# A change to a kernel

A Trainium2 kernel in raw Bass. Each change is traced through the code before it is run; then its result is given, and at the end why.

## The inputs

From the reference program:

~~~python
kernel_name = 'mk_cond_seq_d1_seqx_r4_e78fef'
_drawn_inputs = setup_inputs
def setup_inputs(seed: int=0):
    np.random.seed(seed)
    _w = jnp.asarray
    def _rec_inputs():
        import jax
        import jax.numpy as jnp
        _rk = jax.random.key(seed)
        x = -0.0002928 + 1 * jax.random.normal(jax.random.fold_in(_rk, 1), (32, 64, 256), jnp.float32)
        _lenS = 64 - jax.random.randint(jax.random.fold_in(_rk, 7), (32,), 0, max(1, 64 // 4) + 1, jnp.int32)
        _lenS2 = 64 - jax.random.randint(jax.random.fold_in(_rk, 8), (32,), 0, max(1, 64 // 4) + 1, jnp.int32)
        itok_B_0_7 = jax.random.randint(jax.random.fold_in(_rk, 11), (32,), 0, 8, jnp.int32)
        return (x, itok_B_0_7)
    x, itok_B_0_7 = _rec_inputs()
    def _L0_cond_setup():
        import jax, jax.numpy as jnp
        import numpy as np
        E, H, I = (8, 256, 1024)
        B, S = (4, 256)
        LN_EPS = 1e-12
        key = jax.random.key(seed)
        ks = jax.random.split(key, 8)
        x = jax.random.normal(ks[0], (B, S, H), dtype=jnp.float32)
        expert_idx = jax.random.randint(ks[1], (B,), 0, E, dtype=jnp.int64)
        Wi = jax.random.normal(ks[2], (E, H, I), dtype=jnp.float32) * 0.02
        bi = jnp.zeros((E, I), dtype=jnp.float32)
        Wo = jax.random.normal(ks[3], (E, I, H), dtype=jnp.float32) * 0.02
        bo = jnp.zeros((E, H), dtype=jnp.float32)
        gamma = jnp.ones((E, H), dtype=jnp.float32)
        beta = jnp.zeros((E, H), dtype=jnp.float32)
        return {'input_tensor': x, 'expert_idx': expert_idx, 'Wi': Wi, 'bi': bi, 'Wo': Wo, 'bo': bo, 'gamma': gamma, 'beta': beta}
    _L0_cond_all = _L0_cond_setup()
    _L0_cond_in = {k: v for k, v in _L0_cond_all.items() if k in ('Wi', 'bi', 'Wo', 'bo', 'gamma', 'beta')}
    del _L0_cond_all
    return {'x': x, 'itok_B_0_7': itok_B_0_7, 'L0_cond_Wi': _L0_cond_in['Wi'], 'L0_cond_bi': _L0_cond_in['bi'], 'L0_cond_Wo': _L0_cond_in['Wo'], 'L0_cond_bo': _L0_cond_in['bo'], 'L0_cond_gamma': _L0_cond_in['gamma'], 'L0_cond_beta': _L0_cond_in['beta']}
def setup_inputs(seed=0):
    import zlib
    import numpy as np
    out = dict(_drawn_inputs(seed))
    spreads = {'L0_cond_bi': (0.0, 0.1),
     'L0_cond_bo': (0.0, 0.1),
     'L0_cond_gamma': (1.0, 0.2),
     'L0_cond_beta': (0.0, 0.1)}
    factors = {}
    for name, (base, spread) in spreads.items():
        noise = np.random.default_rng([zlib.crc32(name.encode()), seed]).standard_normal(out[name].shape)
        drawn = base * np.exp(spread * noise) if base else spread * noise
        out[name] = jnp.asarray(drawn.astype(out[name].dtype))
    for name, factor in factors.items():
        out[name] = (out[name] * factor).astype(out[name].dtype)
    return out
~~~

## The kernel

This version passes the check below. Lines that stand in the diff are not repeated here, as marked.

~~~python
from contextlib import ExitStack
import concourse.bass as bass
from concourse import mybir
FP32 = mybir.dt.float32
FP32R = mybir.dt.float32r
I32 = mybir.dt.int32
ALU = mybir.AluOpType
ACT = mybir.ActivationFunctionType
P = 128
LN_EPS = 1e-12
# ... lines 11 to 34 stand in the diff
            return ctx.enter_context(nc.sbuf_tensor(name, shape, dt))
        def pb(name, shape, dt=FP32):
# ... lines 37 to 52 stand in the diff
        gamma_bc = sb("gamma_bc", [P, E, H])
        beta_bc = sb("beta_bc", [P, E, H])
        ident = sb("ident", [P, P])
        r = sb("r", [P, H])
        centred = sb("centred", [P, H])
        stats = sb("stats", [P, 6])
        meanvar = sb("meanvar", [P, 2])
        var_eps = sb("var_eps", [P, 1])
        minus_half = sb("minus_half", [P, 1])
        rstd = sb("rstd", [P, 1])
        scratch = sb("scratch", [P, 1])
# ... lines 64 to 103 stand in the diff
        ranked = sem("ranked")
        permuted = sem("permuted")
        table_ready = sem("table_ready")
# ... lines 107 to 112 stand in the diff
        h_hi_done = sem("h_hi_done")
        h_lo_done = sem("h_lo_done")
        h_used = sem("h_used")
        x_biased = sem("x_biased")
        sums_free = sem("sums_free")
        ln_step = sem("ln_step")
        var_ready = sem("var_ready")
        rstd_ready = sem("rstd_ready")
        y_ready = sem("y_ready")
# ... lines 122 to 128 stand in the diff
            eng.dma_start(wo_in[:, e % 2, :, :], Wo[e, :, :].rearrange("(c p) n -> p c n", p=P)).then_inc(wo_loaded[e % 2], 16)
        def load_rows(eng, dst, src, e0, e1, done):
            eng.dma_start(dst[:, e0:e1, :].rearrange("p e h -> p (e h)"),
                          src[e0:e1, :].rearrange("e h -> (e h)").partition_broadcast(P)).then_inc(done, 16)
# ... lines 133 to 208 stand in the diff
                begin = stop
                if e + 2 < E:
                    load_wi(sp, e + 2)
# ... lines 212 to 226 stand in the diff
            nc.gpsimd.memset(ones[:, :], 1.0).then_inc(const_step, 1)
            nc.gpsimd.memset(ident[:, :], 0.0).then_inc(const_step, 1)
            nc.gpsimd.memset(minus_half[:, :], -0.5).then_inc(const_step, 1)
            pool.wait_ge(const_step, 6)
            nc.gpsimd.affine_select(out=before[:, :], in_=ones[:, :], compare_op=ALU.is_gt, fill=0.0, base=0,
                                    pattern=[[1, B]], channel_multiplier=-1).then_inc(const_step, 1)
# ... lines 233 to 292 stand in the diff
            for e in range(E):
                begin = ends_of[e - 1] if e else 0
# ... lines 295 to 300 stand in the diff
                    act.nop()
                with act.Else():
                    act.nop()
# ... lines 304 to 315 stand in the diff
            def chain(ins):
                steps[0] += 1
                ins.then_inc(sort_step, 1)
                dve.wait_ge(sort_step, steps[0])
            dve.wait_ge(idx_loaded, 16)
# ... lines 321 to 473 stand in the diff
                    with pe.If(last_begin < begin):
                        second_product(n, e - 1)
                    with pe.Else():
                        pe.nop()
            for e in range(E):
# ... lines 479 to 488 stand in the diff
                            second_product_of_last_expert(j, e)
                            pe.nop()
                    pe.nop()
                with pe.Else():
                    second_product_of_last_expert(begin, e)
                    pe.nop()
            last_begin, begin = begin, end
            second_product_of_last_expert(begin, E)
INPUTS = ["x", "itok_B_0_7", "L0_cond_Wi", "L0_cond_bi", "L0_cond_Wo", "L0_cond_bo", "L0_cond_gamma", "L0_cond_beta"]
def kernel(**inputs):
    import numpy as np
    import concourse.bacc as bacc
    from concourse.bass_utils import run_bass_kernel_spmd
    nc = bacc.Bacc("TRN2", target_bir_lowering=False, num_devices=1)
    arrays, args = {}, []
    for name in INPUTS:
        a = np.ascontiguousarray(inputs[name])
        arrays[name + "_dram"] = a
        args.append(nc.dram_tensor(name + "_dram", a.shape, mybir.dt.from_np(a.dtype), kind="ExternalInput").ap())
    y = nc.dram_tensor("y_dram", inputs["x"].shape, FP32, kind="ExternalOutput").ap()
    expert_ffn(nc, *args, y)
    result = run_bass_kernel_spmd(nc, [arrays], core_ids=[0])
    return result.results[0]["y_dram"]
~~~

## The check

Each version is built for the chip and then run in the instruction-level simulator with its race detector on. The run must end, and the outputs must be finite and agree with the reference within bounds. A version can fail by a data race, a semaphore race, a deadlock, NaN or inf, wrong values, a read of memory that it has not written, or a refusal by the build. The simulator fills memory that was never written with NaN and refuses most reads of bytes that still belong to an earlier tile. The race detector takes semaphore waits and drains, with what follows from them, as order. Queue order serves between TensorE's matmuls and transposes, except in the row-tile case below; on another engine it does not order a compute instruction's write after an earlier compute instruction's read, whatever the distance. It also counts as data races, when nothing orders them, two engines on one PSUM bank and 32-partition quadrant, reads included; two matmuls from different row tiles of one tiling mode into one bank and quadrant; and two Pool instructions in which different Q7 cores both read or both write the same 16 partitions, the cores being counted from each operand's start partition. A wait on an engine's compute instruction covers its earlier compute instructions. Most reads of SBUF or PSUM bytes last written under another tensor's name are refused, padding included.

## Change 1, to the kernel above

~~~diff
--- before.py
+++ after.py
@@ -11,24 +11,23 @@
 def expert_ffn(nc, x, idx, Wi, bi, Wo, bo, gamma, beta, out):
     B, S, H = x.shape
     E, _, I = Wi.shape
-    PAIR = P // S
+    TILE = P // S
+    QUAD = 2 * TILE
+    N = QUAD * S
     HC, IC = H // P, I // P
-    MAX_BLOCKS = (B + E) // PAIR
-    TILES = MAX_BLOCKS + 2
-    SLOTS_X = TILES * PAIR
-    PEELED = 4
-    OWN = 2
+    MAX_BLOCKS = (B + (QUAD - 1) * E) // QUAD
+    BLOCKS = MAX_BLOCKS + 1
+    STORE_LAG = 4
+    WARM_UP = 12
     PIECES = 4
-    PER = IC // PIECES
-    STORE_LAG = 6
-    WARM_UP = 12
+    PER = 2 * IC // PIECES
     LN_STEPS = 4
-    assert PAIR == 2
+    assert TILE == 2
     T_BEGIN, T_END, T_WORD = 0, E, 2 * E
     SECOND = B
-    VALID = B * B
-    EXPERT = 2 * VALID
-    T_ALL = T_WORD + TILES
+    THERE = (B * B, 2 * B * B)
+    EXPERT = 4 * B * B
+    T_ALL = T_WORD + 2 * BLOCKS
     ctx = ExitStack()
     with ctx:
         def sb(name, shape, dt=FP32):
@@ -37,16 +36,19 @@
             return ctx.enter_context(nc.psum_tensor(name, shape, dt))
         def sem(name):
             return ctx.enter_context(nc.semaphore(name))
-        wi = sb("wi", [P, E, HC, I])
+        wi_in = sb("wi_in", [P, 2, HC, I])
+        wi_hi = sb("wi_hi", [P, 2, HC, I], FP32R)
+        wi_lo = sb("wi_lo", [P, 2, HC, I], FP32R)
         wo_in = sb("wo_in", [P, 2, IC, H])
         wo_hi = sb("wo_hi", [P, 2, IC, H], FP32R)
         wo_lo = sb("wo_lo", [P, 2, IC, H], FP32R)
-        x_in = sb("x_in", [P, 2 + OWN, H])
-        xs = sb("xs", [P, TILES + 1, H])
-        xT = sb("xT", [P, 2, HC, P])
-        h = sb("h", [P, IC, P])
-        h_hi = sb("h_hi", [P, IC, P], FP32R)
-        h_lo = sb("h_lo", [P, IC, P], FP32R)
+        x_in = sb("x_in", [P, 2, 2, H])
+        xs = sb("xs", [P, BLOCKS + 1, 2, H])
+        xT_hi = sb("xT_hi", [P, HC, N], FP32R)
+        xT_lo = sb("xT_lo", [P, HC, N], FP32R)
+        h = sb("h", [P, IC, N])
+        h_hi = sb("h_hi", [P, IC, N], FP32R)
+        h_lo = sb("h_lo", [P, IC, N], FP32R)
         biT = sb("biT", [P, E * IC])
         bi_rows = sb("bi_rows", [E * IC, P])
         bo_bc = sb("bo_bc", [P, E, H])
@@ -64,40 +66,46 @@
         idx_i = sb("idx_i", [B, 1], I32)
         idx_f = sb("idx_f", [B, 1])
         expert_iota = sb("expert_iota", [B, E])
-        slot_iota = sb("slot_iota", [B, SLOTS_X])
+        slot_iota = sb("slot_iota", [B, 2 * TILE * BLOCKS])
         sample_iota = sb("sample_iota", [B, 1])
         before = sb("before", [B, B])
         ones = sb("ones", [B, B])
         onehot = sb("onehot", [B, E])
-        pairs_i = sb("pairs_i", [B, E], I32)
-        halved_i = sb("halved_i", [B, E], I32)
+        padded_i = sb("padded_i", [B, E], I32)
+        blocks_i = sb("blocks_i", [B, E], I32)
         nblocks = sb("nblocks", [B, E])
         ends = sb("ends", [B, 2 * E])
         place = sb("place", [B, E])
         placed = sb("placed", [B, E])
         slot_of = sb("slot_of", [B, 1])
-        code = sb("code", [B, PAIR])
-        perm = sb("perm", [B, SLOTS_X])
+        code = sb("code", [B, TILE])
+        flagged = sb("flagged", [B, 1])
+        perm = sb("perm", [B, 2 * TILE * BLOCKS])
         table = sb("table", [1, T_ALL], I32)
         preact = pb("preact", [P, IC // 2, 512])
         sums_ps = pb("sums_ps", [P, 2, 512])
         xT_ps = pb("xT_ps", [P, 512])
         tab_ps = pb("tab_ps", [P, 512])
-        def xs_row(n):
-            return xs[:, bass.ds(n, 1), :].rearrange("p o h -> p (o h)")
-        def sums(n):
-            return sums_ps[:, bass.ds(n % 2, 1), 0:H].rearrange("p o h -> p (o h)")
+        def xs_rows(n, tile):
+            return xs[:, bass.ds(n, 1), tile, :].rearrange("p o h -> p (o h)")
+        def sums(tile):
+            return sums_ps[:, tile, 0:H]
         def preact_chunk(c):
-            return preact[:, c // 2, (c % 2) * P:(c % 2 + 1) * P]
+            return preact[:, c // 2, (c % 2) * N:(c % 2 + 1) * N]
+        def piece(part, i):
+            tile, half = i // 2, i % 2
+            return part[:, half * PER:(half + 1) * PER, tile * P:(tile + 1) * P]
         idx_loaded = sem("idx_loaded")
         bi_loaded = sem("bi_loaded")
         bo_loaded = sem("bo_loaded")
         rows_loaded = [sem(f"rows_loaded{e}") for e in range(0, E, 2)]
         wi_loaded = [sem(f"wi_loaded{e}") for e in range(E)]
         wo_loaded = [sem(f"wo_loaded{s}") for s in range(2)]
+        wi_hi_done = sem("wi_hi_done")
+        wi_lo_done = sem("wi_lo_done")
         wo_hi_done = sem("wo_hi_done")
         wo_lo_done = sem("wo_lo_done")
-        first_x_loaded = [sem(f"first_x_loaded{t}") for t in range(OWN)]
+        first_x_loaded = sem("first_x_loaded")
         x_loaded = sem("x_loaded")
         const_step = sem("const_step")
         sort_step = sem("sort_step")
@@ -107,6 +115,7 @@
         biT_ps_ready = sem("biT_ps_ready")
         biT_ready = sem("biT_ready")
         xT_ps_ready = sem("xT_ps_ready")
+        xT_hi_done = sem("xT_hi_done")
         xT_ready = sem("xT_ready")
         preact_ready = sem("preact_ready")
         gelu_done = sem("gelu_done")
@@ -122,7 +131,9 @@
         stored = sem("stored")
         block = ctx.enter_context(nc.Block())
         def load_wi(eng, e):
-            eng.dma_start(wi[:, e, :, :], Wi[e, :, :].rearrange("(k p) n -> p k n", p=P)).then_inc(wi_loaded[e], 16)
+            if e >= 2:
+                eng.wait_ge(wi_lo_done, e - 1)
+            eng.dma_start(wi_in[:, e % 2, :, :], Wi[e, :, :].rearrange("(k p) n -> p k n", p=P)).then_inc(wi_loaded[e], 16)
         def load_wo(eng, e):
             if e >= 2:
                 eng.wait_ge(wo_lo_done, e - 1)
@@ -133,76 +144,70 @@
         def load_gamma_beta(eng, e):
             load_rows(eng, gamma_bc, gamma, e, e + 2, rows_loaded[e // 2])
             load_rows(eng, beta_bc, beta, e, e + 2, rows_loaded[e // 2])
-        def own(t):
-            return isinstance(t, int) and t < OWN
-        def x_buffer(t):
-            return 2 + t if own(t) else t % 2
-        def x_rows(t):
-            if isinstance(t, int):
-                return x_in[:, x_buffer(t), :]
-            return x_in[:, bass.ds(x_buffer(t), 1), :].rearrange("p o h -> p (o h)")
-        def load_block(eng, k, halves=range(PAIR)):
-            t = k + 1
-            w = word(eng, t)
-            if not isinstance(k, int) or k >= OWN:
-                eng.wait_ge(x_loaded, k * (16 * PAIR))
-            if not isinstance(k, int) or k > OWN:
-                eng.wait_ge(x_biased, k)
-                eng.wait_ge(xT_ps_ready, k)
-            for half in halves:
-                eng.dma_start(x_rows(t)[half * S:(half + 1) * S, :],
-                              x[bass.ds(sample(w, half), 1), :, :].rearrange("o s h -> (o s) h")).then_inc(
-                                  first_x_loaded[t] if own(t) else x_loaded, 16)
-        def store_half(eng, n, half, b):
+        def is_first(t):
+            return isinstance(t, int) and t == 0
+        def x_tile(t, tile):
+            return x_in[:, 1 if is_first(t) else 0, tile, :]
+        def load_block(eng, t, tiles=(0, 1)):
+            if not isinstance(t, int):
+                eng.wait_ge(x_biased, t * 2)
+                eng.wait_ge(xT_ps_ready, t)
+            for tile in tiles:
+                w = word(eng, t, tile)
+                for half in range(TILE):
+                    eng.dma_start(x_tile(t, tile)[half * S:(half + 1) * S, :],
+                                  x[bass.ds(sample(w, half), 1), :, :].rearrange("o s h -> (o s) h")).then_inc(
+                                      first_x_loaded if is_first(t) else x_loaded, 16)
+        def store_half(eng, n, tile, half, b):
             eng.dma_start(out[bass.ds(b, 1), :, :].rearrange("o s h -> (o s) h"),
-                          xs_row(n)[half * S:(half + 1) * S, :]).then_inc(stored, 16)
+                          xs_rows(n, tile)[half * S:(half + 1) * S, :]).then_inc(stored, 16)
         def entry(eng, at, hi, lo=0):
             return eng.value_load(table[0:1, bass.ds(at, 1)], min_val=lo, max_val=hi)
         def all_blocks(eng):
-            return entry(eng, T_END + E - 1, MAX_BLOCKS, B // PAIR)
-        def word(eng, t, back=0):
-            return entry(eng, t + (T_WORD - back), E * EXPERT - 1)
+            return entry(eng, T_END + E - 1, MAX_BLOCKS, B // QUAD)
+        def word(eng, t, tile, back=0):
+            return entry(eng, t * 2 + (T_WORD + tile - 2 * back), E * EXPERT - 1)
         def sample(w, half):
             return w // SECOND % B if half else w % B
-        def second_there(w):
-            return w // VALID % 2 > 0
         def expert(eng, w):
             return eng.snap(w // EXPERT)
+        def store_tile(eng, n, tile, w):
+            for half in range(TILE):
+                with eng.If(w // THERE[half] % 2 > 0):
+                    store_half(eng, n, tile, half, sample(w, half))
+                with eng.Else():
+                    eng.nop()
         def store_block(eng, t):
-            w = word(eng, t, STORE_LAG)
-            eng.wait_ge(y_ready, t)
-            store_half(eng, t - (STORE_LAG - 1), 0, sample(w, 0))
-            with eng.If(second_there(w)):
-                store_half(eng, t - (STORE_LAG - 1), 1, sample(w, 1))
-            with eng.Else():
-                eng.nop()
+            words = [word(eng, t, tile, STORE_LAG) for tile in range(2)]
+            eng.wait_ge(y_ready, t * 2)
+            for tile in range(2):
+                store_tile(eng, t - (STORE_LAG - 1), tile, words[tile])
         @block.sync
         def _(sp):
             sp.dma_start(idx_i[:, :], idx.rearrange("(b o) -> b o", o=1)).then_inc(idx_loaded, 16)
             sp.dma_start(bi_rows[:, :], bi.rearrange("e (c p) -> (e c) p", p=P)).then_inc(bi_loaded, 16)
             sp.wait_ge(table_ready, 1)
-            for t in range(OWN + 1):
-                load_block(sp, t - 1, [0])
+            load_block(sp, 0, [0])
+            load_block(sp, 1, [0])
+            load_wi(sp, 1)
             load_rows(sp, bo_bc, bo, 0, E, bo_loaded)
             load_gamma_beta(sp, 0)
-            load_wi(sp, 1)
-            load_block(sp, 3 - 1)
             load_wo(sp, 1)
             blocks = all_blocks(sp)
             begin = 0
             for e in range(E):
                 end = entry(sp, T_END + e, MAX_BLOCKS)
                 stop = sp.snap(end + (end < blocks) + 1).with_bounds(min_val=1, max_val=MAX_BLOCKS + 1)
-                first = PEELED - 1
+                first = 2
                 if e > 0:
-                    first = sp.snap(begin + sum((begin < n) for n in range(1, PEELED)))
+                    first = sp.snap(begin + sum((begin < n) for n in range(1, 3)))
                 with sp.If(first < stop):
-                    with sp.Fori(first, stop) as k:
-                        with sp.If(k > STORE_LAG - 1):
-                            store_block(sp, k.with_bounds(min_val=STORE_LAG, max_val=MAX_BLOCKS))
+                    with sp.Fori(first, stop) as t:
+                        with sp.If(t > STORE_LAG - 1):
+                            store_block(sp, t.with_bounds(min_val=STORE_LAG, max_val=MAX_BLOCKS))
                         with sp.Else():
                             sp.nop()
-                        load_block(sp, k)
+                        load_block(sp, t)
                     sp.nop()
                 with sp.Else():
                     sp.nop()
@@ -212,15 +217,15 @@
                     load_wo(sp, e + 2)
             for more in range(1, STORE_LAG - 1):
                 store_block(sp, blocks + more)
-            w = word(sp, blocks, 1)
-            sp.wait_ge(y_ready, blocks + (STORE_LAG - 1))
-            store_half(sp, blocks, 0, sample(w, 0))
+            w = word(sp, blocks, 0, 1)
+            sp.wait_ge(y_ready, blocks * 2 + (2 * STORE_LAG - 3))
+            store_tile(sp, blocks, 0, w)
             sp.wait_ge(stored, 16 * B)
         @block.gpsimd
         def _(pool):
             nc.gpsimd.iota(expert_iota[:, :], [[1, E]], base=0, channel_multiplier=0,
                            allow_small_or_imprecise_dtypes=True).then_inc(const_step, 1)
-            nc.gpsimd.iota(slot_iota[:, :], [[1, SLOTS_X]], base=0, channel_multiplier=0,
+            nc.gpsimd.iota(slot_iota[:, :], [[1, 2 * TILE * BLOCKS]], base=0, channel_multiplier=0,
                            allow_small_or_imprecise_dtypes=True).then_inc(const_step, 1)
             nc.gpsimd.iota(sample_iota[:, :], [[0, 1]], base=0, channel_multiplier=1,
                            allow_small_or_imprecise_dtypes=True).then_inc(const_step, 1)
@@ -233,60 +238,87 @@
             nc.gpsimd.affine_select(out=ident[:, :], in_=ident[:, :], compare_op=ALU.not_equal, fill=1.0, base=0,
                                     pattern=[[-1, P]], channel_multiplier=1).then_inc(const_step, 1)
             pool.wait_ge(table_ready, 1)
-            def add_bo(t, loads=None):
-                e = expert(pool, word(pool, t))
-                if own(t):
-                    pool.wait_ge(first_x_loaded[t], 16 * PAIR)
+            def split_wo(e):
+                pool.wait_ge(wo_hi_done, e + 1)
+                nc.gpsimd.tensor_tensor(wo_lo[:, e % 2, :, :], wo_in[:, e % 2, :, :],
+                                        wo_hi[:, e % 2, :, :].bitcast(FP32), ALU.subtract).then_inc(wo_lo_done, 1)
+            def add_bo(t):
+                e = expert(pool, word(pool, t, 0))
+                if is_first(t):
+                    pool.wait_ge(first_x_loaded, 16 * QUAD)
                 else:
-                    pool.wait_ge(x_loaded, (loads + (OWN - 1)) * (16 * PAIR))
-                nc.gpsimd.tensor_tensor(xs_row(t + 1), x_rows(t),
-                                        bo_bc[:, bass.ds(e, 1), :].rearrange("p o h -> p (o h)"),
-                                        ALU.add).then_inc(x_biased, 1)
+                    pool.wait_ge(x_loaded, t * (16 * QUAD))
+                for tile in range(2):
+                    nc.gpsimd.tensor_tensor(xs_rows(t + 1, tile), x_tile(t, tile),
+                                            bo_bc[:, bass.ds(e, 1), :].rearrange("p o h -> p (o h)"),
+                                            ALU.add).then_inc(x_biased, 1)
+            def roots(n):
+                for tile in range(2):
+                    pool.wait_ge(var_ready, n * 2 + tile)
+                    nc.gpsimd.tensor_tensor(rstd[:, :], var_eps[:, :], minus_half[:, :],
+                                            ALU.pow).then_inc(rstd_ready, 1)
             blocks = all_blocks(pool)
+            ends_of = [entry(pool, T_END + e, MAX_BLOCKS) for e in range(E)]
+            split_wo(0)
             pool.wait_ge(bo_loaded, 16)
-            for t in range(OWN + 1):
-                add_bo(t, 1)
-            def root(n):
-                pool.wait_ge(var_ready, n)
-                nc.gpsimd.tensor_tensor(rstd[:, :], var_eps[:, :], minus_half[:, :], ALU.pow).then_inc(rstd_ready, 1)
-            with pool.Fori(1, blocks) as n:
-                add_bo(n + 2, n + 1)
-                root(n)
-            root(blocks)
+            add_bo(0)
+            add_bo(1)
+            for e in range(E):
+                begin = ends_of[e - 1] if e else 0
+                if e > 0:
+                    split_wo(e)
+                with pool.If(begin < ends_of[e]):
+                    with pool.Fori(begin, ends_of[e]) as j:
+                        with pool.If(j > 0):
+                            add_bo(j + 1)
+                            roots(j)
+                        with pool.Else():
+                            pool.nop()
+                    pool.nop()
+                with pool.Else():
+                    pool.nop()
+            roots(blocks)
         @block.scalar
         def _(act):
             load_wi(act, 0)
             load_wo(act, 0)
             act.sem_inc(gelu_done, IC)
-            act.sem_inc(h_used, IC)
+            act.sem_inc(h_used, 2 * IC)
+            act.sem_inc(preact_ready, IC)
+            act.sem_inc(var_ready, 1)
+            act.sem_inc(rstd_ready, 1)
             act.sem_inc(h_hi_done, PIECES)
             act.sem_inc(h_lo_done, PIECES)
-            act.sem_inc(y_ready, STORE_LAG - 1)
-            act.sem_inc(x_loaded, OWN * 16 * PAIR - 16 * PAIR)
+            act.sem_inc(y_ready, 2 * STORE_LAG - 2)
             act.wait_ge(const_step, 8)
             nc.scalar.activation(scratch[:, :], minus_half[:, :], ACT.Gelu)
             act.wait_ge(table_ready, 1)
-            for t in range(OWN + 1):
-                load_block(act, t - 1, [1])
+            load_block(act, 0, [1])
+            def split_wi(e):
+                act.wait_ge(wi_loaded[e], 16)
+                if e >= 2:
+                    act.wait_ge(preact_ready, ends_of[e - 2] * IC + IC)
+                nc.scalar.activation(wi_hi[:, e % 2, :, :], wi_in[:, e % 2, :, :], ACT.Copy).then_inc(wi_hi_done, 1)
             def split_wo(e):
                 act.wait_ge(wo_loaded[e % 2], 16 * (e // 2 + 1))
                 if e >= 2:
-                    act.wait_ge(h_used, ends_of[e - 2] * IC + IC)
+                    act.wait_ge(h_used, ends_of[e - 2] * (2 * IC) + 2 * IC)
                 nc.scalar.activation(wo_hi[:, e % 2, :, :], wo_in[:, e % 2, :, :], ACT.Copy).then_inc(wo_hi_done, 1)
             def gelu_block(j):
-                e = expert(act, word(act, j))
+                e = expert(act, word(act, j, 0))
                 for c in range(IC):
                     if c % 2 == 0:
-                        act.wait_ge(preact_ready, j * IC + (c + 2))
+                        act.wait_ge(preact_ready, j * IC + (IC + c + 2))
                     if c % PER == 0:
-                        act.wait_ge(h_lo_done, j * PIECES + (c // PER + 1))
+                        act.wait_ge(h_lo_done, j * PIECES + (PIECES // 2 + c // PER + 1))
                     nc.scalar.activation(h[:, c, :], preact_chunk(c), ACT.Gelu,
                                          bias=biT[:, bass.ds(e * IC + c, 1)]).then_inc(gelu_done, 1)
-                for m in range(PIECES):
-                    act.wait_ge(gelu_done, j * IC + (IC + (m + 1) * PER))
-                    act.wait_ge(h_used, j * IC + (m + 1) * PER)
-                    nc.scalar.activation(h_hi[:, m * PER:(m + 1) * PER, :], h[:, m * PER:(m + 1) * PER, :],
-                                         ACT.Copy).then_inc(h_hi_done, 1)
+                for i in range(PIECES):
+                    act.wait_ge(gelu_done, j * IC + (IC + (i % 2 + 1) * PER))
+                    act.wait_ge(h_used, j * (2 * IC) + (i + 1) * PER)
+                    nc.scalar.activation(piece(h_hi, i), piece(h, i), ACT.Copy).then_inc(h_hi_done, 1)
+            split_wi(0)
+            load_block(act, 1, [1])
             split_wo(0)
             act.wait_ge(biT_ready, 1)
             ends_of = []
@@ -295,6 +327,8 @@
                 ends_of.append(entry(act, T_END + e, MAX_BLOCKS))
                 if e > 0:
                     split_wo(e)
+                if e + 1 < E:
+                    split_wi(e + 1)
                 with act.If(begin < ends_of[e]):
                     with act.Fori(begin, ends_of[e]) as j:
                         gelu_block(j)
@@ -304,12 +338,9 @@
                 if e % 2 == 0 and e + 2 < E:
                     load_gamma_beta(act, e + 2)
             blocks = all_blocks(act)
-            w = word(act, blocks, 1)
-            with act.If(second_there(w)):
-                act.wait_ge(y_ready, blocks + (STORE_LAG - 1))
-                store_half(act, blocks, 1, sample(w, 1))
-            with act.Else():
-                act.nop()
+            w = word(act, blocks, 1, 1)
+            act.wait_ge(y_ready, blocks * 2 + (2 * STORE_LAG - 2))
+            store_tile(act, blocks, 1, w)
         @block.vector
         def _(dve):
             steps = [0]
@@ -321,153 +352,156 @@
             dve.wait_ge(const_step, 8)
             chain(nc.vector.tensor_copy(idx_f[:, :], idx_i[:, :]))
             chain(nc.vector.tensor_scalar(onehot[:, :], expert_iota[:, :], idx_f[:, 0:1], None, ALU.is_equal))
-            chain(nc.vector.scalar_tensor_tensor(code[:, 0:1], idx_f[:, :], float(EXPERT), sample_iota[:, :],
+            chain(nc.vector.tensor_scalar(flagged[:, :], sample_iota[:, :], float(THERE[0]), None, ALU.add))
+            chain(nc.vector.scalar_tensor_tensor(code[:, 0:1], idx_f[:, :], float(EXPERT), flagged[:, :],
                                                  ALU.mult, ALU.add))
-            chain(nc.vector.tensor_scalar(code[:, 1:2], sample_iota[:, :], float(SECOND), float(VALID),
+            chain(nc.vector.tensor_scalar(code[:, 1:2], sample_iota[:, :], float(SECOND), float(THERE[1]),
                                           ALU.mult, ALU.add))
             dve.wait_ge(ranked, 1)
-            chain(nc.vector.tensor_scalar(pairs_i[:, :], tab_ps[0:B, E:2 * E], float(PAIR - 1), None, ALU.add))
-            chain(nc.vector.tensor_scalar(halved_i[:, :], pairs_i[:, :], 1, None, ALU.logical_shift_right))
-            chain(nc.vector.tensor_copy(nblocks[:, :], halved_i[:, :]))
+            chain(nc.vector.tensor_scalar(padded_i[:, :], tab_ps[0:B, E:2 * E], float(QUAD - 1), None, ALU.add))
+            chain(nc.vector.tensor_scalar(blocks_i[:, :], padded_i[:, :], QUAD.bit_length() - 1, None, ALU.logical_shift_right))
+            chain(nc.vector.tensor_copy(nblocks[:, :], blocks_i[:, :]))
             chain(nc.vector.tensor_tensor_scan(ends[:, E:2 * E], ones[:, 0:E], nblocks[:, :], 0.0, ALU.mult, ALU.add))
             chain(nc.vector.tensor_tensor(ends[:, 0:E], ends[:, E:2 * E], nblocks[:, :], ALU.subtract))
-            chain(nc.vector.scalar_tensor_tensor(place[:, :], ends[:, 0:E], float(PAIR), tab_ps[0:B, 0:E],
+            chain(nc.vector.scalar_tensor_tensor(place[:, :], ends[:, 0:E], float(QUAD), tab_ps[0:B, 0:E],
                                                  ALU.mult, ALU.add))
             chain(nc.vector.scalar_tensor_tensor(placed[:, :], place[:, :], 1.0, onehot[:, :],
                                                  ALU.mult, ALU.mult, accum_out=slot_of[:, :]))
             chain(nc.vector.tensor_scalar(perm[:, :], slot_iota[:, :], slot_of[:, 0:1], None, ALU.is_equal))
             chain(nc.vector.tensor_copy(table[0:1, T_BEGIN:T_WORD], ends[0:1, :]))
             dve.wait_ge(permuted, 1)
-            nc.vector.tensor_copy(table[0:1, T_WORD:T_ALL], tab_ps[0:1, 2 * E:2 * E + TILES]).then_inc(table_ready, 1)
+            nc.vector.tensor_copy(table[0:1, T_WORD:T_ALL], tab_ps[0:1, 2 * E:2 * E + 2 * BLOCKS]).then_inc(table_ready, 1)
             dve.wait_ge(table_ready, 1)
             dve.wait_ge(biT_ps_ready, 1)
             nc.vector.tensor_copy(biT[:, :], tab_ps[:, 256:256 + E * IC]).then_inc(biT_ready, 1)
-            def copy_xT(t):
+            def split_xT(t):
                 dve.wait_ge(xT_ps_ready, t + 1)
-                nc.vector.tensor_copy(xT[:, bass.ds(t % 2, 1), :, :].rearrange("p o k n -> p (o k n)"),
-                                      xT_ps[:, 0:H]).then_inc(xT_ready, 1)
-            def layer_norm(n, e):
-                dve.wait_ge(x_biased, n)
-                dve.wait_ge(h_used, n * IC + IC)
-                row = xs_row(n)
-                nc.vector.tensor_tensor(r[:, :], sums(n), row, ALU.add).then_inc(sums_free, 1)
-                dve.wait_ge(sums_free, n + 2)
+                transposed = xT_ps[:, 0:HC * N].rearrange("p (k n) -> p k n", k=HC)
+                nc.vector.tensor_copy(xT_hi[:, :, :], transposed).then_inc(xT_hi_done, 1)
+                dve.wait_ge(xT_hi_done, t + 1)
+                nc.vector.tensor_tensor(xT_lo[:, :, :], transposed, xT_hi[:, :, :].bitcast(FP32),
+                                        ALU.subtract).then_inc(xT_ready, 1)
+            def layer_norm(n, tile, e):
+                q = n * 2 + tile
+                dve.wait_ge(x_biased, n * 2)
+                dve.wait_ge(h_used, q * IC + IC)
+                row = xs_rows(n, tile)
+                nc.vector.tensor_tensor(r[:, :], sums(tile), row, ALU.add).then_inc(sums_free, 1)
+                dve.wait_ge(sums_free, q + 2)
                 nc.vector.bn_stats(stats[:, :], r[:, :]).then_inc(ln_step, 1)
-                dve.wait_ge(ln_step, n * LN_STEPS + 1)
+                dve.wait_ge(ln_step, q * LN_STEPS + 1)
                 dve.sem_inc(ln_step, 1)
                 nc.vector.bn_aggr(meanvar[:, :], stats[:, :]).then_inc(ln_step, 1)
-                dve.wait_ge(ln_step, n * LN_STEPS + 3)
+                dve.wait_ge(ln_step, q * LN_STEPS + 3)
                 nc.vector.tensor_scalar(var_eps[:, :], meanvar[:, 1:2], LN_EPS, None, ALU.add).then_inc(var_ready, 1)
                 nc.vector.scalar_tensor_tensor(centred[:, :], r[:, :], meanvar[:, 0:1],
                                                gamma_bc[:, bass.ds(e, 1), :].rearrange("p o h -> p (o h)"),
                                                ALU.subtract, ALU.mult).then_inc(ln_step, 1)
-                dve.wait_ge(ln_step, n * LN_STEPS + 4)
-                dve.wait_ge(rstd_ready, n)
+                dve.wait_ge(ln_step, q * LN_STEPS + 4)
+                dve.wait_ge(rstd_ready, q)
                 nc.vector.scalar_tensor_tensor(row, centred[:, :], rstd[:, 0:1],
                                                beta_bc[:, bass.ds(e, 1), :].rearrange("p o h -> p (o h)"),
                                                ALU.mult, ALU.add).then_inc(y_ready, 1)
             blocks = all_blocks(dve)
-            very_last_expert = expert(dve, word(dve, blocks, 1))
+            very_last_expert = expert(dve, word(dve, blocks, 0, 1))
             ends_of = [entry(dve, T_END + e, MAX_BLOCKS) for e in range(E // 2)]
-            dve.sem_inc(sums_free, 2)
-            dve.sem_inc(ln_step, LN_STEPS)
-            def split_wo(e):
-                dve.wait_ge(wo_hi_done, e + 1)
-                nc.vector.tensor_tensor(wo_lo[:, e % 2, :, :], wo_in[:, e % 2, :, :],
-                                        wo_hi[:, e % 2, :, :].bitcast(FP32), ALU.subtract).then_inc(wo_lo_done, 1)
-            def split_h(j):
-                for m in range(PIECES):
-                    dve.wait_ge(h_hi_done, j * PIECES + (PIECES + m + 1))
-                    nc.vector.tensor_tensor(h_lo[:, m * PER:(m + 1) * PER, :], h[:, m * PER:(m + 1) * PER, :],
-                                            h_hi[:, m * PER:(m + 1) * PER, :].bitcast(FP32),
+            dve.sem_inc(sums_free, 3)
+            dve.sem_inc(ln_step, 2 * LN_STEPS)
+            def split_wi(e):
+                dve.wait_ge(wi_hi_done, e + 1)
+                nc.vector.tensor_tensor(wi_lo[:, e % 2, :, :], wi_in[:, e % 2, :, :],
+                                        wi_hi[:, e % 2, :, :].bitcast(FP32), ALU.subtract).then_inc(wi_lo_done, 1)
+            def split_h(j, pieces):
+                for i in pieces:
+                    dve.wait_ge(h_hi_done, j * PIECES + (PIECES + i + 1))
+                    nc.vector.tensor_tensor(piece(h_lo, i), piece(h, i), piece(h_hi, i).bitcast(FP32),
                                             ALU.subtract).then_inc(h_lo_done, 1)
-            for t in range(OWN):
-                copy_xT(t)
-            split_wo(0)
+            split_wi(0)
+            split_xT(0)
             ends_of += [entry(dve, T_END + e, MAX_BLOCKS) for e in range(E // 2, E)]
             for e in range(E):
                 begin, end = ends_of[e - 1] if e else 0, ends_of[e]
-                if e > 0:
-                    split_wo(e)
+                if e + 1 < E:
+                    split_wi(e + 1)
                 if e % 2 == 0:
                     dve.wait_ge(rows_loaded[e // 2], 16 * 2)
                 with dve.If(begin < end):
                     with dve.Fori(begin, end) as j:
-                        last_expert = expert(dve, word(dve, j, 1))
-                        copy_xT(j + 2)
-                        split_h(j)
+                        last_expert = expert(dve, word(dve, j, 0, 1))
+                        split_xT(j + 1)
+                        split_h(j, (0, 1))
                         with dve.If(j > 0):
-                            layer_norm(j, last_expert)
+                            layer_norm(j, 0, last_expert)
+                        with dve.Else():
+                            dve.nop()
+                        split_h(j, (2, 3))
+                        with dve.If(j > 0):
+                            layer_norm(j, 1, last_expert)
                         with dve.Else():
                             dve.nop()
                     dve.nop()
                 with dve.Else():
                     dve.nop()
-            layer_norm(blocks, very_last_expert)
+            for tile in range(2):
+                layer_norm(blocks, tile, very_last_expert)
         @block.tensor
         def _(pe):
             pe.wait_ge(const_step, 8)
             pe.wait_ge(sort_step, 2)
             nc.tensor.matmul(tab_ps[0:B, 0:E], before[:, :], onehot[:, :], start=True, stop=True)
             nc.tensor.matmul(tab_ps[0:B, E:2 * E], ones[:, :], onehot[:, :], start=True, stop=True).then_inc(ranked, 1)
-            pe.wait_ge(sort_step, 12)
-            for half in range(PAIR):
-                last = nc.tensor.matmul(tab_ps[0:1, 2 * E:2 * E + TILES], code[:, half:half + 1],
-                                        perm[:, :].rearrange("b (t s) -> b s t", s=PAIR)[:, half, :],
-                                        start=(half == 0), stop=(half == PAIR - 1))
+            pe.wait_ge(sort_step, 13)
+            for half in range(TILE):
+                last = nc.tensor.matmul(tab_ps[0:1, 2 * E:2 * E + 2 * BLOCKS], code[:, half:half + 1],
+                                        perm[:, :].rearrange("b (t s) -> b s t", s=TILE)[:, half, :],
+                                        start=(half == 0), stop=(half == TILE - 1))
             last.then_inc(permuted, 1)
             pe.wait_ge(bi_loaded, 16)
             pe.wait_ge(table_ready, 1)
             nc.tensor.transpose(tab_ps[:, 256:256 + E * IC], bi_rows[:, :],
                                 ident[0:E * IC, 0:E * IC]).then_inc(biT_ps_ready, 1)
             for _ in range(WARM_UP):
-                nc.tensor.matmul(preact_chunk(0), ident[:, :], ident[:, :], start=True, stop=True)
-            def transpose_from(buffer):
+                nc.tensor.matmul(preact[:, 0, 0:P], ident[:, :], ident[:, :], start=True, stop=True)
+            def transpose_x(t):
+                if is_first(t):
+                    pe.wait_ge(first_x_loaded, 16 * QUAD)
+                else:
+                    pe.wait_ge(x_loaded, t * (16 * QUAD))
+                    pe.wait_ge(xT_ready, t)
                 for k in range(HC):
-                    last = nc.tensor.transpose(xT_ps[:, k * P:(k + 1) * P],
-                                               x_in[:, buffer, k * P:(k + 1) * P], ident[:, :])
+                    for tile in range(2):
+                        at = k * N + tile * P
+                        last = nc.tensor.transpose(xT_ps[:, at:at + P], x_tile(t, tile)[:, k * P:(k + 1) * P],
+                                                   ident[:, :])
                 last.then_inc(xT_ps_ready, 1)
-            def transpose_x(t, loads=None):
-                if own(t):
-                    pe.wait_ge(first_x_loaded[t], 16 * PAIR)
-                else:
-                    pe.wait_ge(x_loaded, (loads + (OWN - 1)) * (16 * PAIR))
-                if not isinstance(t, int) or t > 0:
-                    pe.wait_ge(xT_ready, t)
-                if own(t):
-                    transpose_from(x_buffer(t))
-                else:
-                    with pe.If(t % 2 > 0):
-                        transpose_from(1)
-                    with pe.Else():
-                        transpose_from(0)
             def first_product(j, e):
                 pe.wait_ge(xT_ready, j + 1)
                 for c in range(IC):
                     if c % 2 == 0:
                         pe.wait_ge(gelu_done, j * IC + (c + 2))
                     for k in range(HC):
-                        last = nc.tensor.matmul(preact_chunk(c), wi[:, e, k, c * P:(c + 1) * P],
-                                                xT[:, bass.ds(j % 2, 1), k, :].rearrange("p o n -> p (o n)"),
-                                                start=(k == 0), stop=(k == HC - 1))
+                        for w, xT in ((wi_hi, xT_hi), (wi_hi, xT_lo), (wi_lo, xT_hi)):
+                            last = nc.tensor.matmul(preact_chunk(c), w[:, e % 2, k, c * P:(c + 1) * P], xT[:, k, :],
+                                                    start=(k == 0 and w is wi_hi and xT is xT_hi),
+                                                    stop=(k == HC - 1 and w is wi_lo))
                     last.then_inc(preact_ready, 1)
             def second_product(n, e):
-                into = sums(n)
-                pe.wait_ge(sums_free, n)
                 pe.wait_ge(wo_lo_done, e + 1)
-                for m in range(PIECES):
-                    chunks = range(m * PER, (m + 1) * PER)
-                    pe.wait_ge(h_hi_done, n * PIECES + (m + 1))
+                for i in range(PIECES):
+                    tile, half = i // 2, i % 2
+                    chunks = range(half * PER, (half + 1) * PER)
+                    if half == 0:
+                        pe.wait_ge(sums_free, n * 2 + tile)
+                    pe.wait_ge(h_hi_done, n * PIECES + (i + 1))
                     for c in chunks:
                         for w in (wo_hi, wo_lo):
-                            nc.tensor.matmul(into, h_hi[:, c, :], w[:, e % 2, c, :],
+                            nc.tensor.matmul(sums(tile), h_hi[:, c, tile * P:(tile + 1) * P], w[:, e % 2, c, :],
                                              start=(c == 0 and w is wo_hi), stop=False)
-                    pe.wait_ge(h_lo_done, n * PIECES + (m + 1))
+                    pe.wait_ge(h_lo_done, n * PIECES + (i + 1))
                     for c in chunks:
-                        nc.tensor.matmul(into, h_lo[:, c, :], wo_hi[:, e % 2, c, :],
+                        nc.tensor.matmul(sums(tile), h_lo[:, c, tile * P:(tile + 1) * P], wo_hi[:, e % 2, c, :],
                                          start=False, stop=(c == IC - 1)).then_inc(h_used, 1)
             transpose_x(0)
-            transpose_x(1)
             last_begin, begin, end = 0, 0, entry(pe, T_END, MAX_BLOCKS)
             def second_product_of_last_expert(n, e):
                 if e > 0:
@@ -479,10 +513,10 @@
                 if e > 0:
                     last_begin, begin, end = begin, end, entry(pe, T_END + e, MAX_BLOCKS)
                 with pe.If(begin < end):
-                    pe.wait_ge(wi_loaded[e], 16)
+                    pe.wait_ge(wi_lo_done, e + 1)
                     with pe.Fori(begin, end) as j:
                         first_product(j, e)
-                        transpose_x(j + 2, j + 1)
+                        transpose_x(j + 1)
                         with pe.If(j > begin):
                             second_product(j, e)
                         with pe.Else():
~~~

### Trace

1. Hunks in order.
- Constants: QUAD=4, N=256, MAX_BLOCKS=14, BLOCKS=15, STORE_LAG=4, PER=4, THERE=(1024, 2048), EXPERT=4096, T_ALL=46.
- Buffers: `wi_in/hi/lo` on two slots, `x_in` [P,2,2,H], `xs` 16 rows of 2 tiles, single-buffered `xT_hi/xT_lo`, wider `h*`, new `flagged`, larger `perm`.
- PSUM helpers: `sums(tile)`, 256-column `preact_chunk`, full-bank `xT_ps`.
- Semaphores: `wi_hi_done`, `wi_lo_done`, `xT_hi_done`, one `first_x_loaded`.
- Sync: `load_wi` waits, new loads, stores and words. Pool: takes `split_wo`, per-expert loop, `roots`. Scalar: new seeds, `split_wi`, pieces. Vector: table, `split_xT`, `split_wi`, `layer_norm` per tile. Tensor: wait 13, transposes, both products.

2. Space. Weights take 6 x 16384 = 98304 bytes per partition; `x_in` 4096; `xs` 32768; `xT` 4096; `h` group 24576; three row tables 24576; the rest under 6000. The total is about 194 KB, against the roughly 208 KiB usable that the Trainium skill's SBUF page gives. PSUM is 4+2+1+1 = 8 banks. It fits.

3. Table. Is the word unambiguous? It sums idx*4096+1024+b0 and 32*b1+2048; the maximum is 28672+1024+31+992+2048 = 32767 = E*EXPERT-1. `w % 32`, `w // 32 % 32`, and the flags at 1024 and 2048 decode it. An empty word is 0: sample 0, no store, and the expert is read only from tile 0, which every real block fills. Blocks are (count+3)>>2, with shift `bit_length()-1` = 2. At most 14 blocks, 56 slots of 60. Chains: idx_f 1, onehot 2, flagged 3, code 4 and 5, padded 6, blocks_i 7, nblocks 8, scan 9, begins 10, place 11, placed 12, perm 13. PE's waits for 2 and 13 match. Columns 16 to 45 do not meet 256 to 319.

4. Indices. j is at most 13, so `add_bo(j + 1)` reads words up to 16+28+1 = 45, the last entry, and writes `xs` row 15 of 0..15 at most. Sync's t reaches 14.

5. x loads. Block 0 uses buffer 1, `first_x_loaded` 64. Block 1 uses buffer 0, `x_loaded` 64. Can load 2 overwrite block 1? It waits `x_biased` 4 and `xT_ps_ready` 2, which are both Pool adds of block 1 and its transposes. Sync's `begin = stop` carries over: with end0=3, stop is 5 and t=2,3,4, then the next expert starts at 5. With end0=0, stop is 2 and nothing runs. The final t is `blocks`, the dummy that the last transpose and add consume. Each load adds 64, so `t * 64` is exact.

6. Single-buffered xT. Does `split_xT(j + 1)` overwrite xT while `first_product(j)` reads it? It waits `xT_ps_ready` j+2; that increment sits on the last transpose of block j+1, which PE issues after `first_product(j)`. The check lets a wait on an engine's compute instruction cover its earlier compute instructions, and the Trainium skill's TensorE page has matmuls completing in program order. The vector engine's own earlier read of `xT_hi` is covered because `transpose_x(t)` first waits `xT_ready` t. That wait also frees the `xT_ps` bank.

7. First product. `gelu_done` starts at 8; PE for block j, c=0 waits 8j+2, two gelus of block j-1, which frees bank 0. Scalar waits `preact_ready` 8j+8+2, seeded with 8, so both chunks of the bank are finished before it reads. Start clears the whole bank's bits, as the PSUM page states, but chunk c has ended before c+1 starts. The three hi/lo passes start once, at k=0 with hi*hi.

8. Pieces. Piece i is tile i//2, half i%2. Gelu chunk 0 of block j rewrites both tiles of half 0, so pieces 0 and 2 of block j-1 must be read: it waits `h_lo_done` 4j+3, where seed 4 plus 4(j-1) plus 3 is piece 2. Chunk 4 waits 4j+4. Each lo piece waited for its hi piece. `h_hi` piece i waits `h_used` 16j+4(i+1); seed 16 plus row j's first i+1 pieces gives exactly that. `h_lo` follows through `h_hi_done`.

9. Sums and layer norm. Row 1 tile 0 is q=2. `h_used` 16+8 = 24 = 2*8+8. `sums_free` is seeded 3: row 1 waits 2 and 3, row 2 waits 4 and 5, after q=2 and q=3 increments. `ln_step` seed 8: 9, 10, 11, 12 match q*4+1, +3, +4. `var_ready` and `rstd_ready` seed 1: waits of 2 need one real increment, and the vector engine cannot post the next variance before consuming the root. Pool's next `rstd` write waits for a variance issued after the previous reader. Seeds on Scalar precede its `wi_hi` copy, on which the products depend, so no wait can be met by another mix.

10. Weight slots. Can Scalar overwrite `wi_hi[e%2]` while the vector engine's split of e-2 reads it, if expert e-2 is empty and PE never waited? `split_wi(e)` waits `wi_loaded[e]`, and `load_wi(e)` waited `wi_lo_done` e-1, which is that split. PE's readers are covered by `preact_ready` ends[e-2]*8+8. The wo chain is the same with `wo_lo_done` and `h_used` ends[e-2]*16+16. Pool's `wo_lo` write follows `wo_hi_done`.

11. Cycle? Scalar at e waits for the second product of row ends[e-2]. PE issues it in the first trip of expert e-1, or in its Else branch if that is empty. It needs `wo_lo_done` e-1 and layer norms of earlier rows, both behind. `load_wi(e + 2)` follows x loads up to t=end_e+1, which need `add_bo(end_e)` and `transpose_x(end_e)`, both in trip end_e-1 of expert e at the latest. The vector engine's `split_wi(e + 1)` needs only first products through e-1. `split_h(j, (2, 3))` after `layer_norm(j, 0)` needs `second_product(j)`, which does not need block j's gelu. No cycle appears.

12. Stores. Seed 6: row n tile 1 brings `y_ready` to 2n+6 = 2t for t=n+3. The loop stores rows 1..blocks-3, the tail blocks-2 and blocks-1, and the end waits 2*blocks+5 and +6 store the last row. 32 stores give 512.

13. Operands. Vector subtract has one PSUM input; Pool touches only SBUF; matmul outputs are 256 columns. Transposes fill the 512 columns of one bank and the copy's (k n) view matches `k * N + tile * P`.

14. Weighing: no fault was found. The riskiest access is the rewrite of the single `xT_hi`; `dve.wait_ge(xT_ps_ready, t + 1)` closes it. Remaining risk lies in builder limits, such as registers for Pool's eight ends. The forecast is a pass.

Verdict before the run: it passes the check (chance of passing: 88 in 100).

### Result

The version passed the check.

## Why change 1 passed

A near version deadlocked:

~~~text
DeadlockException: Deadlock detected!
simulate(): machine quiescent with 7 timeline(s) still parked — deadlock:
  Core 0: DVE waits for an instruction of its own.
  The program has branches, so an instruction said to be still to come may never run.
  Core 0: DVE is stuck at I-4896 (BNStats, kernel.py:391): sums_free (Sem139) is 4 and must be >= 5. DVE I-4886 (TensorTensor, kernel.py:389) adds 1 on each pass of its loop, and DVE is stuck in that loop at I-4896; 15 more instructions would add to it.
[cut]
~~~

From that version to this one:

~~~diff
--- before.py
+++ after.py
@@ -388,5 +388,5 @@
                 row = xs_rows(n, tile)
                 nc.vector.tensor_tensor(r[:, :], sums(tile), row, ALU.add).then_inc(sums_free, 1)
-                dve.wait_ge(sums_free, q + 3)
+                dve.wait_ge(sums_free, q + 2)
                 nc.vector.bn_stats(stats[:, :], r[:, :]).then_inc(ln_step, 1)
                 dve.wait_ge(ln_step, q * LN_STEPS + 1)
~~~

The per-tile renumbering could most easily have broken the counts on `sums_free`. `dve.sem_inc(sums_free, 3)` seeds it with 3. The first real row is n=1, so tile 0 gives q=2, and the add into `r` brings the count to 4. `dve.wait_ge(sums_free, q + 2)` asks for exactly 4, so `bn_stats` starts once its own producer has completed. Tile 1 gives q=3 and 5 against 5, and the match holds for every later q.

The near version asked for `q + 3`, which is 5 at q=2. Only the vector engine's next add could supply it, and that add stands behind the wait. The message shows this: `sums_free` "is 4 and must be >= 5", with DVE stuck at the BNStats and the adding TensorTensor in the same loop.

The same count paces TensorE. `pe.wait_ge(sums_free, n * 2 + tile)` asks for 2 and 3 in row 1, which the seed meets, and for 4 and 5 in row 2, which the adds at q=2 and q=3 meet. No `sums(tile)` bank is therefore restarted before its add has read it. The rule that a queue cannot pass a wait fed only by its own later instruction is in the message: "DVE waits for an instruction of its own."

On a chip. No chip run of this version is shown, and a pass in the simulator leaves that open.

The trace in hindsight. The forecast was right. Step 9 holds the deciding seed of 3 and the counts for TensorE, but it never compares `q + 2` with the count after the vector engine's own add. That comparison, 4 against 4 at q=2, is the one that the near version breaks.

Step 13 is false in "matmul outputs are 256 columns". That holds for the two products; the table matmuls write 8 or 30 columns and the warm-up matmuls 128.

Step 4 is false in having `add_bo(j + 1)` read words up to 45. It reads only `word(pool, t, 0)`, so its last entry is 16+28 = 44; entry 45 is tile 1 of block 14, which `load_block` reads. The bound of `table` still holds.

Step 11 is too narrow in saying that `split_wi(e + 1)` on the vector engine "needs only first products through e-1". It waits for `wi_hi_done`, and Scalar reaches that copy only after `split_wo(e)`, whose wait on `h_used` needs the second product of row ends[e-2] when e is at least 2. That product lies behind as well, by the step's own first argument, so its conclusion stands.

The other counts recount correctly, among them the word maximum 32767, the waits 2 and 13 on `sort_step`, and the `y_ready` waits. The result settles step 14's doubt about registers for this build.

To carry over. When a per-block counter becomes per-tile, recount every waiter on it from seed and first index, including the wait by which an engine awaits its own preceding instruction: here seed 3 plus one add must equal `q + 2` at q=2.
